# Attention output projection moved from float32 matmuls to split high/low float32r products, for both the projection weights and the head outputs

A Trainium2 kernel in raw Bass, reviewed for correctness before it was run.

## The reference

~~~python
import numpy as np
import jax
import jax.numpy as jnp
def _softmax(x, axis=-1):
    return jax.nn.softmax(x, axis=axis)
def _gelu(x):
    return jax.nn.gelu(x, approximate=True)
def _silu(x):
    return jax.nn.silu(x)
def _sigmoid(x):
    return jax.nn.sigmoid(x)
def _layernorm(x, axis=-1, eps=1e-05):
    m = jnp.mean(x, axis=axis, keepdims=True)
    v = jnp.var(x, axis=axis, keepdims=True)
    return (x - m) / jnp.sqrt(v + eps)
def _scatter_add(tgt, idx, src, axis=0):
    return tgt.at[idx].add(src)
def _segment_sum(src, seg, n):
    return jax.ops.segment_sum(src, seg, n)
kernel_name = 'mk_prb_d1_jaxref_r8_ee417d'
def setup_inputs(seed: int=0):
    np.random.seed(seed)
    _w = jnp.asarray
    def _L0_attn_setup():
        import jax, jax.numpy as jnp
        import numpy as np
        import math
        B, T, E, H, DQ, NB, MAXLEN = (4, 128, 128, 16, 64, 10, 128)
        NEG = -1000000000.0
        def _attn_forward(X, Wq, bq, Wk, Wv, Wproj, bproj, Wr, br, b_nd):
            b, t, e = X.shape
            maxlen = b_nd.shape[1]
            nb = b_nd.shape[0]
            h = H
            dq = Wq.shape[1] // h
            Q = (X @ Wq + bq).reshape(b, t, h, dq).transpose(0, 2, 1, 3)
            K = (X @ Wk).reshape(b, t, h, dq).transpose(0, 2, 1, 3)
            V = (X @ Wv).reshape(b, t, h, dq).transpose(0, 2, 1, 3)
            R = (X @ Wr + br).reshape(b, t, h, nb).transpose(0, 2, 1, 3)
            d = jnp.arange(t)[:, None] - jnp.arange(t)[None, :]
            valid = (d >= 0) & (d < maxlen)
            bias = jnp.where(valid, 0.0, NEG).astype(jnp.float32)
            D_ntT = jnp.where(valid[None, :, :], b_nd[:, jnp.clip(d, 0, maxlen - 1)], 0.0)
            extra = jnp.einsum('bhtn,ntp->bhtp', R, D_ntT)
            logits = jnp.einsum('bhtd,bhpd->bhtp', Q, K) / math.sqrt(dq) + bias + extra
            W = jax.nn.softmax(logits, axis=-1)
            A = jnp.einsum('bhtp,bhpd->bhtd', W, V)
            A = A.transpose(0, 2, 1, 3).reshape(b, t, h * dq)
            return A @ Wproj + bproj
        key = jax.random.key(seed)
        k = jax.random.split(key, 10)
        X = jax.random.normal(k[0], (B, T, E), jnp.float32)
        Wq = jax.random.normal(k[1], (E, H * DQ), jnp.float32) * (0.1 / math.sqrt(E))
        bq = jnp.zeros((H * DQ,), jnp.float32)
        Wk = jax.random.normal(k[2], (E, H * DQ), jnp.float32) * (0.2 / math.sqrt(E))
        Wv = jax.random.normal(k[3], (E, H * DQ), jnp.float32) * (1.0 / math.sqrt(E))
        Wproj = jax.random.normal(k[4], (H * DQ, E), jnp.float32) * (1.0 / math.sqrt(H * DQ))
        bproj = jnp.zeros((E,), jnp.float32)
        Wr = jax.random.normal(k[5], (E, H * NB), jnp.float32) * (0.1 / math.sqrt(E))
        br = jnp.zeros((H * NB,), jnp.float32)
        b_nd = jax.random.normal(k[6], (NB, MAXLEN), jnp.float32) * 0.2
        return dict(X=X, Wq=Wq, bq=bq, Wk=Wk, Wv=Wv, Wproj=Wproj, bproj=bproj, Wr=Wr, br=br, b_nd=b_nd)
    _L0_attn_in = _L0_attn_setup()
    def _L0_ffn_setup():
        import jax, jax.numpy as jnp
        import numpy as np
        TOP_K = 2
        key = jax.random.key(seed)
        ks = jax.random.split(key, 6)
        B, T, H, E, F = (2, 256, 128, 8, 512)
        s = 0.02
        return {'hidden_states': jax.random.normal(ks[0], (B, T, H), dtype=jnp.float32), 'router_w': jax.random.normal(ks[1], (E, H), dtype=jnp.float32) * s, 'w1': jax.random.normal(ks[2], (E, F, H), dtype=jnp.float32) * s, 'b1': jax.random.normal(ks[3], (E, F), dtype=jnp.float32) * s, 'w2': jax.random.normal(ks[4], (E, H, F), dtype=jnp.float32) * s, 'b2': jax.random.normal(ks[5], (E, H), dtype=jnp.float32) * s}
    _L0_ffn_in = _L0_ffn_setup()
    _d = {'L0_attn_X': _L0_attn_in['X'], 'L0_attn_Wq': _L0_attn_in['Wq'], 'L0_attn_bq': _L0_attn_in['bq'], 'L0_attn_Wk': _L0_attn_in['Wk'], 'L0_attn_Wv': _L0_attn_in['Wv'], 'L0_attn_Wproj': _L0_attn_in['Wproj'], 'L0_attn_bproj': _L0_attn_in['bproj'], 'L0_attn_Wr': _L0_attn_in['Wr'], 'L0_attn_br': _L0_attn_in['br'], 'L0_attn_b_nd': _L0_attn_in['b_nd'], 'L0_ffn_router_w': _L0_ffn_in['router_w'], 'L0_ffn_w1': _L0_ffn_in['w1'], 'L0_ffn_b1': _L0_ffn_in['b1'], 'L0_ffn_w2': _L0_ffn_in['w2'], 'L0_ffn_b2': _L0_ffn_in['b2']}
    _x0 = _d['L0_attn_X']
    _d['L0_attn_X'] = jax.random.normal(jax.random.fold_in(jax.random.key(seed), 1), (32, 256, 128), dtype=_x0.dtype)
    del _x0
    return _d
def reference(L0_attn_X, L0_attn_Wq, L0_attn_bq, L0_attn_Wk, L0_attn_Wv, L0_attn_Wproj, L0_attn_bproj, L0_attn_Wr, L0_attn_br, L0_attn_b_nd, L0_ffn_router_w, L0_ffn_w1, L0_ffn_b1, L0_ffn_w2, L0_ffn_b2):
    def _L0_attn_ref(X, Wq, bq, Wk, Wv, Wproj, bproj, Wr, br, b_nd):
        import jax, jax.numpy as jnp
        import numpy as np
        import math
        B, T, E, H, DQ, NB, MAXLEN = (4, 128, 128, 16, 64, 10, 128)
        NEG = -1000000000.0
        def _attn_forward(X, Wq, bq, Wk, Wv, Wproj, bproj, Wr, br, b_nd):
            b, t, e = X.shape
            maxlen = b_nd.shape[1]
            nb = b_nd.shape[0]
            h = H
            dq = Wq.shape[1] // h
            Q = (X @ Wq + bq).reshape(b, t, h, dq).transpose(0, 2, 1, 3)
            K = (X @ Wk).reshape(b, t, h, dq).transpose(0, 2, 1, 3)
            V = (X @ Wv).reshape(b, t, h, dq).transpose(0, 2, 1, 3)
            R = (X @ Wr + br).reshape(b, t, h, nb).transpose(0, 2, 1, 3)
            d = jnp.arange(t)[:, None] - jnp.arange(t)[None, :]
            valid = (d >= 0) & (d < maxlen)
            bias = jnp.where(valid, 0.0, NEG).astype(jnp.float32)
            D_ntT = jnp.where(valid[None, :, :], b_nd[:, jnp.clip(d, 0, maxlen - 1)], 0.0)
            extra = jnp.einsum('bhtn,ntp->bhtp', R, D_ntT)
            logits = jnp.einsum('bhtd,bhpd->bhtp', Q, K) / math.sqrt(dq) + bias + extra
            W = jax.nn.softmax(logits, axis=-1)
            A = jnp.einsum('bhtp,bhpd->bhtd', W, V)
            A = A.transpose(0, 2, 1, 3).reshape(b, t, h * dq)
            return A @ Wproj + bproj
        return _attn_forward(X, Wq, bq, Wk, Wv, Wproj, bproj, Wr, br, b_nd)
    def _L0_ffn_ref(hidden_states, router_w, w1, b1, w2, b2):
        import jax, jax.numpy as jnp
        import numpy as np
        TOP_K = 2
        x = hidden_states
        router_logits = jnp.einsum('bth,eh->bte', x, router_w)
        topk_values, topk_indices = jax.lax.top_k(router_logits, TOP_K)
        topk_weights = jax.nn.softmax(topk_values.astype(jnp.float32), axis=-1).astype(x.dtype)
        h1 = jnp.einsum('bth,efh->btef', x, w1) + b1
        h1 = jax.nn.gelu(h1, approximate=False)
        expert_outputs = jnp.einsum('btef,ehf->bteh', h1, w2) + b2
        gather_idx = topk_indices[..., None]
        topk_expert_outputs = jnp.take_along_axis(expert_outputs, gather_idx, axis=2)
        mixed_output = jnp.sum(topk_expert_outputs * topk_weights[..., None], axis=2)
        return mixed_output
    x = L0_attn_X
    xn = _layernorm(x, axis=-1)
    x = x + _L0_attn_ref(xn, L0_attn_Wq, L0_attn_bq, L0_attn_Wk, L0_attn_Wv, L0_attn_Wproj, L0_attn_bproj, L0_attn_Wr, L0_attn_br, L0_attn_b_nd) + _L0_ffn_ref(xn, L0_ffn_router_w, L0_ffn_w1, L0_ffn_b1, L0_ffn_w2, L0_ffn_b2)
    return x
_drawn_inputs = setup_inputs
def setup_inputs(seed=0):
    import zlib
    import numpy as np
    out = dict(_drawn_inputs(seed))
    spreads = {'L0_attn_bq': (0.0, 0.8), 'L0_attn_bproj': (0.0, 0.1), 'L0_attn_br': (0.0, 0.8)}
    factors = {'L0_attn_Wq': 8.0,
     'L0_attn_Wk': 8.0,
     'L0_attn_Wr': 6.967,
     'L0_attn_b_nd': 4.653,
     'L0_ffn_b1': 8.0,
     'L0_ffn_b2': 3.954}
    for name, (base, spread) in spreads.items():
        noise = np.random.default_rng([zlib.crc32(name.encode()), seed]).standard_normal(out[name].shape)
        drawn = base * np.exp(spread * noise) if base else spread * noise
        out[name] = jnp.asarray(drawn.astype(out[name].dtype))
    for name, factor in factors.items():
        out[name] = (out[name] * factor).astype(out[name].dtype)
    return out
~~~

## The kernel before

This version passed the check below.

Parts that the change does not touch are left out, as marked.

~~~python
from contextlib import ExitStack
import concourse.bass as bass
from concourse import mybir
ALU = mybir.AluOpType
ACT = mybir.ActivationFunctionType
AX_X = mybir.AxisListType.X
F32 = mybir.dt.float32
F32R = mybir.dt.float32r
U32 = mybir.dt.uint32
I32 = mybir.dt.int32
P = 128
BANK = 512
NEG = -1.0e9
BIG = 3.0e38
EPS = 1e-5
def at(start, size):
    return slice(start, start + size) if isinstance(start, int) else bass.ds(start, size)
def here(i, h, heads, start):
    return heads if h >= 0 else not isinstance(i, int) or i > start
def wait_from(engine, semaphore, value):
    if not isinstance(value, int) or value > 0:
        engine.wait_ge(semaphore, value)
# ... lines 23 to 29 left out
def build(nc, X, Wq, bq, Wk, Wv, Wproj, bproj, Wr, br, b_nd, router_w, w1, b1, w2, b2, out):
    B, T, E = X.shape
    NB, WIN = b_nd.shape
    H = Wr.shape[1] // NB
    DQ = Wq.shape[1] // H
    NX, FF, _ = w1.shape
    TILES = B * T // P
    PAIRS = H // 2
    QUADS = H // 4
    FC = FF // P
    BLOCKS = B * T // BANK
    PER = BANK // P
    TOP = 2
    PLACES = (TOP * B * T - NX) // BANK + NX
    HALF = B // 2
    GROUPS = H // PER
    RS = 3 * PER * NB
    SCALE = 1.0 / float(DQ) ** 0.5
    PB = 8
    LB = 4
    ROWS_AHEAD = 4
    assert E == P and WIN == P and T == 2 * P and 2 * DQ == P and FC == 4 and NX == 8 and H == 16
    ctx = ExitStack()
    with ctx:
# ... lines 54 to 61 left out
        def sem(name):
            return ctx.enter_context(nc.semaphore(name))
        acc = sb("acc", [P, TILES, E])
        xnT = sb("xnT", [P, B * T])
        wqk_hi = sb("wqk_hi", [P, 2, H * DQ], F32R)
        wqk_lo = sb("wqk_lo", [P, 2, H * DQ], F32R)
        wr_hi = sb("wr_hi", [P, GROUPS * RS], F32R)
        wr_lo = sb("wr_lo", [P, GROUPS * RS], F32R)
        basis = sb("basis", [RS, BANK], F32R)
        minus_low = sb("minus_low", [P, 1])
        one = sb("one", [P, 1])
        wv_hi = sb("wv_hi", [P, H * DQ], F32R)
        wv_lo = sb("wv_lo", [P, H * DQ], F32R)
        wproj = sb("wproj", [P, PAIRS, E])
        ident = sb("ident", [P, P])
        brev = sb("brev", [NB, WIN])
        place = sb("place", [P, TILES, TOP], U32)
        wtop = sb("wtop", [P, TILES, TOP])
        owner = sb("owner", [1, PLACES + 1], U32)
        shared = top[0]
        ROW1, ROW2 = 2 * FF + FC, FF + E
        w1s = sb("w1s", [P, NX, ROW1], F32R)
        w2s = sb("w2s", [P, NX, ROW2])
# ... lines 85 to 129 left out
        lgT = sb("lgT", [NX, BANK])
        rw_r = sb("rw_r", [NX, E])
        b_r = sb("b_r", [NB, WIN])
        brev_hi = sb("brev_hi", [NB, WIN], F32R)
        brev_lo = sb("brev_lo", [NB, WIN], F32R)
        bT = sb("bT", [P, NB])
        b1_r = sb("b1_r", [NX * FC, P])
        br_bc = sb("br_bc", [P, H * NB])
        flip = sb("flip", [P, P])
        assert top[0] <= shared + NX * ROW1 * 4, (top[0] - shared, NX * ROW1 * 4)
        top[0] = shared
        w1b = sb("w1b", [P, 2, ROW1], F32R)
        w2b = sb("w2b", [P, 2, ROW2])
        placed = sb("placed", [P, ROWS_AHEAD, PER, E])
        xb_hi = sb("xb_hi", [P, 2, BANK], F32R)
        xb_lo = sb("xb_lo", [P, 2, BANK], F32R)
        hid = sb("hid", [P, 2, FC, BANK])
        experts_end = top[0]
        top[0] = shared
# ... lines 149 to 154 left out
        r_raw = sb("r_raw", [RS, 2, BANK])
        r_hi = sb("r_hi", [RS, 2, BANK], F32R)
        qk = sb("qk", [P, 2, 2, T])
        low = sb("low", [P, LB, 2])
        prob = sb("prob", [P, PB, 2 * P])
        total = sb("total", [P, PB, 2])
        inv = sb("inv", [P, PB, 2])
        yrow_at = top[0]
        probT = sb("probT", [P, 4, 3 * P])
        headT = sb("headT", [P, 2, T])
        xrow = sb("xrow", [P, PER, E])
        yget = sb("yget", [P, PER, TOP, E])
        at_now = sb("at_now", [P, PER, TOP], U32)
        assert top[0] - PER * TOP * 4 - (TOP + 1) * PER * E * 4 >= experts_end
        attention_end = top[0]
        top[0] = yrow_at
        assert yrow_at >= experts_end
        yrow = sb("yrow", [P, 2, PER, E])
        assert top[0] <= yrow_at + 4 * 3 * P * 4
# ... lines 174 to 182 left out
        ps = ctx.enter_context(nc.psum_tensor("ps", [P, 8, BANK], F32))
        ROW = 2 * P
        skew = nc.dram_tensor("skew", [2 * H * P * ROW], F32)
        xn_d = nc.dram_tensor("xn_d", [B * T, E], F32)
        x_place = nc.dram_tensor("x_place", [PLACES * BANK, E], F32)
        y_place = nc.dram_tensor("y_place", [PLACES * BANK, E], F32)
        w1_d = nc.dram_tensor("w1_d", [NX, P, ROW1], F32)
        w2_d = nc.dram_tensor("w2_d", [NX, P, ROW2], F32)
# ... lines 191 to 201 left out
        var_ready = sem("var_ready")
        std_ready = sem("std_ready")
        rstd_ready = sem("rstd_ready")
        route_chain = sem("route_chain")
        prep_made = sem("prep_made")
        prep_high = sem("prep_high")
        prep_low = sem("prep_low")
        wv_split = sem("wv_split")
        wr_split = sem("wr_split")
        brev_split = sem("brev_split")
        basis_zero = sem("basis_zero")
        basis_in = sem("basis_in")
        mask_made = sem("mask_made")
        xn_made = sem("xn_made")
        xnT_psum = sem("xnT_psum")
        xnT_made = sem("xnT_made")
        lgT_psum = sem("lgT_psum")
        lgT_made = sem("lgT_made")
        lg_psum = sem("lg_psum")
# ... lines 221 to 267 left out
        skew_out = [sem(f"skew_out{n}") for n in range(2)]
        skew_in = [sem(f"skew_in{u}") for u in range(2 * GROUPS)]
        logit_made = sem("logit_made")
        prob_made = sem("prob_made")
        inv_made = sem("inv_made")
        norm_made = sem("norm_made")
        pT_psum = sem("pT_psum")
        pT_made = sem("pT_made")
        head_psum = sem("head_psum")
        head_made = sem("head_made")
        out_psum = sem("out_psum")
        attn_added = sem("attn_added")
        out_done = sem("out_done")
        PREP = [("w2", NX, False), ("small", 3, False), ("brev", 1, False), ("w1", NX, True)]
        FIRST, SPLITS_BEFORE = {}, []
        n = s = 0
        for name, count, split in PREP:
            FIRST[name] = n
            for _ in range(count):
# ... lines 287 to 289 left out
        PREP_GROUPS, PREP_SPLITS = n, s
        RING = 4
        XT_BANK, LGT_BANK, LG_BANK = (4, 5), 6, 7
        H_BANK, Y_BANK, XB_BANK = (0, 1, 2, 3), (4, 5), (7, 6)
        S_BANK, PT_BANK, KEY_BANK, HEAD_BANK, MISC_BANK = (0, 1), (2, 3), 4, 5, (6, 7)
        QK_MEAN_BANK, WV_MEAN_BANK, WR_MEAN_BANK = (4, 5, 6, 7), (4, 5), 6
        UNITS = [(0, 0, "v", 0, 0, 0), (0, 1, "g", 3, 0, 0), (1, 0, "r", 0, 0, 1), (1, 1, "g", 3, 1, 0),
# ... lines 297 to 299 left out
        UNITS_FINAL = [unit for unit in UNITS if not unit[5]]
        START = [("r", 0, 0), ("r", 1, 0)] + [("g", g, t) for g in range(3) for t in range(2)]
        POSITIONS_OWN = [(g, t) for _, _, kind, g, t, ahead in UNITS if kind == "g" and not ahead]
        POSITIONS_AHEAD = [(g, t) for _, _, kind, g, t, ahead in UNITS if kind == "g" and ahead]
        LAG = 4
        MOVES = (2, 3, 3, 4, 5, 6, 6, 7)
        MOVES_FINAL = (1, 1, 2, 2, 3, 3, 4, 4)
        ADDS = (1, 2)
# ... lines 308 to 318 left out
        BLOCKS_FIRST = 3
        BLOCK_TURNS = (PLACES - BLOCKS_FIRST - 2) // ROWS_AHEAD
# ... lines 321 to 325 left out
        def _(sp):
# ... lines 327 to 334 left out
            sp.dma_start(b1_r[:, :], b1.rearrange("e (c f) -> (e c) f", c=FC)).then_inc(small_in, 16)
            sp.dma_start(bq_bc[:, :], bq.partition_broadcast(P)).then_inc(small_in, 16)
            sp.dma_start(br_bc[:, :], br.partition_broadcast(P)).then_inc(small_in, 16)
            sp.dma_start(bproj_bc[:, :], bproj.partition_broadcast(P)).then_inc(small_in, 16)
            sp.dma_start(w2s[:, :, FF:ROW2], b2.partition_broadcast(P)).then_inc(small_in, 16)
            sp.dma_start(wqk_r[:, 0, :], Wq).then_inc(attn_in, 16)
            sp.dma_start(wqk_r[:, 1, :], Wk).then_inc(attn_in, 16)
            sp.dma_start(wr_r[:, :], Wr).then_inc(attn_in, 16)
            sp.dma_start(wv_r[:, :], Wv).then_inc(attn_in, 16)
            sp.dma_start(wproj[:, :, :], Wproj.rearrange("(k d) e -> d k e", d=P)).then_inc(attn_in, 16)
            sp.wait_ge(prep_made, FIRST["small"])
            sp.dma_start(stage[:, :, :], w1.rearrange("e (c f) h -> f (e c) h", c=FC)).then_inc(w1_in, 16)
            sp.wait_ge(fill_made, 1)
            sp.dma_start(skew_rows(0, 0, H, P, P, ROW),
                         fill[:, :].unsqueeze(1).broadcast_to([P, H, P])).then_inc(filled, 16)
            sp.wait_ge(prep_high, FIRST["small"])
            sp.wait_ge(small_in, 112)
            sp.dma_start(w2_d[:, :, :].rearrange("e p c -> p e c"), w2s[:, :, :]).then_inc(w_stored, 16)
            xn_v = xn_d[:, :].rearrange("(u p) e -> p u e", p=P)
# ... lines 354 to 387 left out
            def read_unit(i, g, t):
                wait_apart(sp, skew_out[t], (i * GROUPS + g + 1) * 16 * (t + 1), filled)
                wait_apart(sp, logit_made, i * PAIRS + 2 * (g + 1) - PAIRS, filled)
                dst, src = extra[:, PER * g:PER * g + PER, t * P:(t + 1) * P], skew_rows(t, PER * g, PER, P - 1, P, ROW - 1)
                sp.dma_start(dst, src).then_inc(skew_in[2 * g + t], 16)
# ... lines 393 to 435 left out
            def experts(b, u, v):
# ... lines 437 to 440 left out
                if not isinstance(b, int) or b > 0:
                    second_weights(b, u, None)
                    block_out(b - 1, 1 - u, None)
            sp.wait_ge(logit_made, HALF * PAIRS)
            first_weights(0, 0, 0)
            second_weights(0, 0, 0)
# ... lines 447 to 475 left out
        def _(pool):
# ... lines 477 to 503 left out
            pool.wait_ge(wv_split, 1)
            nc.gpsimd.tensor_tensor(wv_lo[:, :], wv_r[:, :], wv_hi[:, :].bitcast(F32), ALU.subtract).then_inc(wv_split, 1)
            pool.wait_ge(small_in, 112)
            with pool.Fori(0, BLOCKS) as k:
# ... lines 508 to 518 left out
            def split_q(i, par):
# ... lines 520 to 524 left out
                nc.gpsimd.tensor_tensor(xq_lo[:, par, :], xq[:, :], xq_hi[:, par, :].bitcast(F32),
                                        ALU.subtract).then_inc(xq_made, 1)
            def round_weights(seq, k):
                wait_apart(pool, r_copied, 2 * seq + (k + 1), const_made)
# ... lines 529 to 538 left out
            def sequence(i, par, way, start, heads=True, more=True):
                moves = MOVES_FINAL if way is FORTH and not more else MOVES
                for j in range(PAIRS if heads else LAG):
                    if j == 0 and heads and more:
                        wait_apart(pool, s_psum, i * PAIRS, const_made)
                        split_q(i + 1, 1 - par)
                    pair = j - 1
                    if here(i, pair, heads, start):
                        wait_apart(pool, inv_made, i * PAIRS + pair + 1, const_made)
                        for h in (2 * pair % PB, 2 * pair % PB + 1):
                            nc.gpsimd.tensor_scalar(prob[:, h, 0:P], prob[:, h, 0:P], inv[:, h, 0:1], 1.0,
# ... lines 550 to 572 left out
            FORTH, BACK = "forth", "back"
            pool.wait_ge(xnT_made, 1)
            for s0, way in ((0, FORTH), (HALF, BACK)):
                s1 = s0 + HALF
                if way is BACK:
                    pool.wait_ge(s_psum, HALF * PAIRS)
                split_q(s0, 0)
                for k in range(2):
# ... lines 581 to 592 left out
        def _(act):
            def prep_copy(g, dst, src, scale=1.0):
                act.wait_ge(prep_made, g + 1)
                nc.scalar.activation(dst, src, ACT.Copy, scale=scale).then_inc(prep_high, 1)
            def bank(g, parts=P, cols=BANK):
# ... lines 598 to 600 left out
                prep_copy(g + e, w2s[:, e, 0:FF], bank(g + e))
            g = FIRST["small"]
            prep_copy(g, rwT[:, :], bank(g, P, NX))
            prep_copy(g + 1, bT[:, :], bank(g + 1, P, NB))
            prep_copy(g + 2, b1T[:, :], bank(g + 2, P, NX * FC))
            prep_copy(FIRST["brev"], brev[:, :], bank(FIRST["brev"], NB, WIN), -1.0)
            for w, scale in enumerate((1.0, -SCALE)):
                act.wait_ge(qk_centred, 3 if w == 0 else 5)
                nc.scalar.activation(wqk_hi[:, w, :], wqk_r[:, w, :], ACT.Copy, scale=scale).then_inc(qk_high, 1)
            act.wait_ge(var_ready, 1)
            nc.scalar.activation(std[:, :], var[:, :], ACT.Sqrt).then_inc(std_ready, 1)
            for k in range(2):
                act.wait_ge(xnT_psum, k + 1)
                nc.scalar.copy(xnT[:, k * BANK:(k + 1) * BANK], ps[:, XT_BANK[k % 2], :]).then_inc(xnT_made, 1)
            with act.Fori(1, BLOCKS // 2) as kk:
                for u in range(2):
                    act.wait_ge(xnT_psum, 2 * kk + (u + 1))
                    nc.scalar.copy(xnT[:, at((2 * kk + u) * BANK, BANK)],
                                   ps[:, XT_BANK[u], :]).then_inc(xnT_made, 1)
            for u in range(2):
                act.wait_ge(xn_out[u], BLOCKS // 2 * 16)
            for e in range(NX):
                prep_copy(FIRST["w1"] + e, w1s[:, e, 0:FF], bank(FIRST["w1"] + e))
            act.wait_ge(route, 1)
            nc.scalar.activation(ex[:, :], m2[:, :], ACT.Exp).then_inc(route_exp, 1)
            def values(count, b, seq, half, tile):
                act.wait_ge(misc_psum, count + 1)
                wait_from(act, head_psum, (seq - 1) * QUADS + (half + 1) * QUADS // 2)
                nc.scalar.copy(val[:, tile, half * BANK:(half + 1) * BANK], ps[:, b, :]).then_inc(val_made, 1)
            def weights(count, b, seq, k):
                act.wait_ge(misc_psum, count + 1)
                wait_from(act, r_made, 2 * seq + (k - 1))
                nc.scalar.copy(r_raw[:, k, :], ps[0:RS, b, :]).then_inc(r_copied, 1)
            def positions(count, b, seq, g):
                act.wait_ge(misc_psum, count + 1)
                wait_from(act, skew_out[1], (seq * GROUPS + g) * 32)
                nc.scalar.copy(gst[:, 1, :], ps[:, b, :]).then_inc(g_made[1], 1)
            def unit(count, b, kind, k, t, seq):
                if kind == "v":
# ... lines 640 to 642 left out
                elif t == 1:
                    positions(count, b, seq, k)
            def keys(i, pair):
                act.wait_ge(key_psum, i * PAIRS + pair + 1)
                wait_from(act, s_psum, i * PAIRS + pair - 1)
                nc.scalar.copy(qk[:, pair % 2, :, :].rearrange("p n k -> p (n k)"),
                               ps[:, KEY_BANK, :]).then_inc(key_made, 1)
            def sequence(i, start, heads=True, more=True):
                for j in range(PAIRS if heads else LAG):
# ... lines 652 to 655 left out
                    if heads:
                        for t, (a, b) in enumerate(((0, P), (P, 2 * P))):
                            act.wait_ge(logit0_made if t == 0 else logit_made, i * PAIRS + (j + 1))
                            for h in (2 * j, 2 * j + 1):
                                if t == 0:
                                    wait_from(act, pT_psum, i * H + (h + 1 - PB))
                                ins = nc.scalar.activation(prob[:, h % PB, a:b], logit[:, h % LB, a:b], ACT.Exp,
                                                           scale=-1.0, bias=low[:, h % LB, t:t + 1],
                                                           accum_out=total[:, h % PB, t:t + 1])
                        ins.then_inc(prob_made, 1)
                    for n, kind, k, t, ahead in units_at(j, 1, more) if heads else []:
                        unit(len(START) + i * len(UNITS) + n, MISC_BANK[n % 2], kind, k, t, i + ahead)
                    if j % 2 == 0 and here(i, j - 4, heads, start):
                        quad = (j - 4) // 2
                        act.wait_ge(head_psum, i * QUADS + (quad + 1))
                        wait_from(act, out_psum, i * QUADS + quad)
                        nc.scalar.copy(headT[:, :, :].rearrange("p n t -> p (n t)"),
                                       ps[:, HEAD_BANK, :]).then_inc(head_made, 1)
            def experts(b, u, k):
                if not isinstance(b, int) or b + 1 < PLACES:
                    high_part(b + 1, 1 - u)
                for c in range(FC):
                    if c == 0:
                        wait_from(act, y_psum, b - 1)
                        act.wait_ge(w1b_in[u], 16 * k + 16)
                    act.wait_ge(hid_psum, b * FC + c + 1)
                    nc.scalar.activation(hid[:, u, c, :], ps[:, H_BANK[c], :], ACT.Gelu,
                                         bias=w1b[:, u, 2 * FF + c:2 * FF + c + 1].bitcast(F32)).then_inc(hid_made, 1)
            def high_part(b, u):
                act.wait_ge(xb_psum, b + 1)
                wait_from(act, hid_psum, (b - 1) * FC)
                nc.scalar.copy(xb_hi[:, u, :], ps[:, XB_BANK[u], :]).then_inc(xb_high, 1)
            for s0 in (0, HALF):
                s1 = s0 + HALF
# ... lines 690 to 708 left out
        def _(dve):
# ... lines 710 to 714 left out
            GRP = 8
# ... lines 716 to 734 left out
            for k in range(2):
                cols = slice(k * BANK, (k + 1) * BANK)
                nc.vector.tensor_tensor(bq_bc[:, cols], bq_bc[:, cols], ps[:, QK_MEAN_BANK[k], :],
                                        ALU.subtract).then_inc(qk_centred, 1)
            dve.wait_ge(qk_centred, 2)
            nc.vector.scalar_tensor_tensor(out=wqk_r[:, 0, :], in0=bq_bc[:, :], scalar=1.0 / E, in1=wqk_r[:, 0, :],
# ... lines 741 to 751 left out
            nc.vector.tensor_tensor(br_bc[:, :], br_bc[:, :], ps[:, WR_MEAN_BANK, 0:H * NB],
                                    ALU.subtract).then_inc(centred, 1)
            dve.wait_ge(centred, 3)
            nc.vector.scalar_tensor_tensor(out=wr_r[:, :], in0=br_bc[:, :], scalar=1.0 / E, in1=wr_r[:, :],
                                           op0=ALU.mult, op1=ALU.add).then_inc(centred, 1)
            dve.wait_ge(centred, 4)
            def low_part(g, dst, hi, src, scale):
                dve.wait_ge(prep_high, g + 1)
                nc.vector.scalar_tensor_tensor(out=dst, in0=src, scalar=scale, in1=hi, op0=ALU.mult,
                                               op1=ALU.subtract).then_inc(prep_low, 1)
            for w, scale in enumerate((1.0, -SCALE)):
                dve.wait_ge(qk_high, w + 1)
                nc.vector.scalar_tensor_tensor(out=wqk_lo[:, w, :], in0=wqk_r[:, w, :], scalar=scale,
                                               in1=wqk_hi[:, w, :].bitcast(F32), op0=ALU.mult,
                                               op1=ALU.subtract).then_inc(qk_low, 1)
            dve.wait_ge(attn_in, 80)
            parts = [P, GROUPS, 3, PER * NB]
            wr_v = wr_r[:, :].rearrange("p (g c) -> p g c", g=GROUPS).unsqueeze(2).broadcast_to(parts)
            hi_v, lo_v = (w[:, :].rearrange("p (g s c) -> p g s c", g=GROUPS, s=3) for w in (wr_hi, wr_lo))
            dve.wait_ge(prep_high, FIRST["brev"] + 1)
            nc.vector.tensor_copy(hi_v, wr_v).then_inc(wr_split, 1)
            nc.vector.tensor_copy(brev_hi[:, :], brev[:, :]).then_inc(brev_split, 1)
            dve.wait_ge(wr_split, 1)
            nc.vector.tensor_tensor(lo_v, wr_v, hi_v.bitcast(F32), ALU.subtract).then_inc(wr_split, 1)
            dve.wait_ge(brev_split, 1)
            nc.vector.tensor_tensor(brev_lo[:, :], brev[:, :], brev_hi[:, :].bitcast(F32), ALU.subtract
                                    ).then_inc(brev_split, 1)
            dve.wait_ge(std_ready, 1)
            nc.vector.reciprocal(rstd[:, :], std[:, :]).then_inc(rstd_ready, 1)
            dve.wait_ge(rstd_ready, 1)
            def norm_block(k, u, half):
                wait_from(dve, xnT_psum, k - 1)
                wait_from(dve, xn_out[u], half * 16)
                for n in range(PER):
                    ins = nc.vector.tensor_scalar(
                        xn[:, u, n, :], acc[:, at(PER * k + n, 1), :].rearrange("p a b -> p (a b)"),
                        mean[:, at(PER * k + n, 1)], rstd[:, at(PER * k + n, 1)],
# ... lines 789 to 841 left out
            link(nc.vector.tensor_tensor(one2[:, :, :], one2[:, :, :], over(r1), ALU.is_equal))
            nc.vector.tensor_tensor(m2[:, :], m2[:, :], m1[:, :], ALU.subtract).then_inc(route, 1)
            link(nc.vector.tensor_tensor(chosen[:, :, :], one1[:, :, :], one2[:, :, :], ALU.add))
            src, d = chosen, 1
# ... lines 846 to 900 left out
            def copy_probs(i, h):
                dve.wait_ge(pT_psum, i * H + h + 1)
                wait_from(dve, head_psum, i * QUADS + h // 4)
                nc.vector.tensor_tensor(probT[:, h % 4, 0:2 * P], ps[:, PT_BANK[h % 2], 0:2 * P], keep[:, 0:2 * P], ALU.mult)
                nc.vector.tensor_tensor(probT[:, h % 4, 2 * P:], ps[:, PT_BANK[h % 2], P:2 * P], keep[:, 2 * P:],
                                        ALU.mult).then_inc(pT_made, 1)
            def sequence(i, start, heads=True, more=True):
                for j in range(PAIRS if heads else LAG):
                    pair = j - 1
                    if here(i, pair, heads, start):
                        h = 2 * pair % PB
                        dve.wait_ge(prob_made, i * PAIRS + pair + 1)
                        wait_from(dve, norm_made, 2 * (i * H + 2 * pair + 2 - PB))
                        nc.vector.reciprocal(inv[:, h:h + 2, :], total[:, h:h + 2, :]).then_inc(inv_made, 1)
                    if heads:
                        if j % 2 == 0:
                            wait_apart(dve, skew_in[j], (i + 1) * 16, const_made)
                            dve.wait_ge(skew_in[j + 1], (i + 1) * 16)
                        wait_apart(dve, s_psum, i * PAIRS + j + 1, const_made)
                        wait_apart(dve, prob_made, i * PAIRS + j + 1 - LB // 2, const_made)
                        for t, (a, b) in enumerate(((0, P), (P, 2 * P))):
                            if t == 1:
                                nc.vector.copy_predicated(ps[:, 0:2, P:2 * P], upto[:, :].bitcast(U32).unsqueeze(1).broadcast_to([P, 2, P]),
                                                          ps[:, 0:2, 2 * P:3 * P]).then_inc(logit_merged, 1)
                                wait_apart(dve, logit_merged, i * PAIRS + j + 1, const_made)
                            for n in range(2):
                                h = 2 * j + n
# ... lines 928 to 939 left out
                        if t == 0:
                            positions(len(START) + i * len(UNITS) + n, MISC_BANK[n % 2], i + ahead, k)
                    if here(i, j - 2, heads, start):
                        copy_probs(i, 2 * (j - 2) + 1)
                    for n, kind, k, t, ahead in units_at(j, 0, more) if heads else []:
                        if kind == "r":
                            weights(i + 1, k)
                    if j in ADDS and start == HALF and here(i, -1, heads, start) and heads:
                        add_rows(i - HALF - 1, ADDS.index(j), i - 1)
            def add_heads(i, quad):
                dve.wait_ge(out_psum, i * QUADS + (quad + 1))
                wait_from(dve, attn_added, i * QUADS + quad)
                seq = i if quad >= 0 else i - 1
                x = acc[:, at(2 * seq, 2), :]
                nc.vector.tensor_tensor(x, ps[:, HEAD_BANK, 0:2 * E].rearrange("p (t e) -> p t e", t=2), x,
                                        ALU.add).then_inc(attn_added, 1)
            def add_rows(n, k, done):
                if k == 0:
                    wait_from(dve, fetched, (n + 1) * (PER * TOP * 16))
                    dve.wait_ge(attn_added, QUADS * done)
                else:
                    dve.wait_ge(added, TOP * n + 1)
# ... lines 962 to 967 left out
            def low_x(b, u):
                dve.wait_ge(xb_high, b + 1)
                wait_from(dve, hid_psum, (b - 1) * FC)
                nc.vector.tensor_tensor(xb_lo[:, u, :], ps[:, XB_BANK[u], :], xb_hi[:, u, :].bitcast(F32),
                                        ALU.subtract).then_inc(xb_low, 1)
            def block_y(b, u, k):
                dve.wait_ge(y_psum, b + 1)
# ... lines 975 to 1009 left out
        def _(pe):
# ... lines 1011 to 1019 left out
            for e in range(NX):
                b = room(FIRST["w2"] + e)
                for c in range(FC):
                    mm = nc.tensor.transpose(ps[:, b, c * P:(c + 1) * P], stage[:, FC * e + c, :], ident[:, :])
                mm.then_inc(prep_made, 1)
            pe.wait_ge(small_in, 112)
            for k, (src, rows, cols) in enumerate(((rw_r, NX, E), (b_r, NB, WIN), (b1_r, NX * FC, P))):
                b = room(FIRST["small"] + k)
                nc.tensor.transpose(ps[0:cols, b, 0:rows], src[:, :], ident[0:rows, 0:rows]).then_inc(prep_made, 1)
            b = room(FIRST["brev"])
            pe.wait_ge(prep_high, FIRST["small"] + 2)
            nc.tensor.matmul(ps[0:NB, b, 0:WIN], bT[:, :], flip[:, :], start=True, stop=True).then_inc(prep_made, 1)
            pe.wait_ge(attn_in, 80)
            for w in range(2):
                for k in range(2):
# ... lines 1035 to 1044 left out
            def turn(k, u):
                pe.wait_ge(xn_made, k + 1)
                wait_from(pe, xnT_made, k - 1)
                for n in range(PER):
                    mm = nc.tensor.transpose(ps[:, XT_BANK[u], n * P:(n + 1) * P], xn[:, u, n, :], ident[:, :])
                mm.then_inc(xnT_psum, 1)
            def router(k):
                pe.wait_ge(xnT_made, k + 1)
# ... lines 1053 to 1055 left out
            def router_back(k):
                wait_apart(pe, lgT_made, k + 1, const_made)
                wait_apart(pe, lg_made, k, const_made)
                for n in range(PER):
                    mm = nc.tensor.transpose(ps[:, LG_BANK, n * NX:(n + 1) * NX], lgT[:, n * P:(n + 1) * P],
                                             ident[0:NX, 0:NX])
                mm.then_inc(lg_psum, 1)
            pe.wait_ge(prep_high, FIRST["small"] + 1)
            turn(0, 0)
# ... lines 1065 to 1084 left out
            pe.wait_ge(prep_low, PREP_SPLITS)
            def product(dst, parts, start=True, stop=True):
                (a_hi, a_lo), (b_hi, b_lo) = parts
                nc.tensor.matmul(dst, a_hi, b_hi, start=start, stop=False)
# ... lines 1089 to 1095 left out
            def turn_x(b, v, turn):
                if isinstance(b, int) and b == 1:
                    pe.wait_ge(attn_added, HALF * QUADS)
                pe.wait_ge(rows_in[v], 16 * turn + 16)
                wait_from(pe, xb_low, b - 1)
                for t in range(PER):
                    mm = nc.tensor.transpose(ps[:, XB_BANK[v % 2], t * P:(t + 1) * P], placed[:, v, t, :], ident[:, :])
                mm.then_inc(xb_psum, 1)
            def expert_in(b, u, k):
                pe.wait_ge(w1b_in[u], 16 * k + 16)
# ... lines 1106 to 1111 left out
            def expert_out(b, u, k):
# ... lines 1113 to 1115 left out
                for t in range(PER):
                    for c in range(FC):
                        mm = nc.tensor.matmul(ps[:, Y_BANK[u], t * P:(t + 1) * P], hid[:, u, c, t * P:(t + 1) * P],
                                              w2b[:, u, c * P:(c + 1) * P], start=(c == 0), stop=(c == FC - 1))
                mm.then_inc(y_psum, 1)
            def experts(b, u, k, v, turn):
                if not isinstance(b, int) or b + 1 < PLACES:
# ... lines 1123 to 1130 left out
            def unit(b, kind, n, tile, seq, par):
# ... lines 1132 to 1142 left out
                else:
                    pe.wait_ge(r_made, 2 * seq + (n // 2 + 1))
                    a = n % 2 * T + tile * P
                    mm = nc.tensor.matmul(ps[:, b, :], rT[:, n // 2, a:a + P], basis[:, :],
                                          start=True, stop=True)
                mm.then_inc(misc_psum, 1)
            def units(i, par, slot, place, more):
                table = UNITS if more else UNITS_FINAL
                for n, kind, k, t, ahead in units_at(slot, place, more):
# ... lines 1152 to 1156 left out
                    unit(MISC_BANK[n % 2], kind, k, t, i + ahead, par if not ahead else 1 - par)
            def keys(i, par, pair):
                wait_from(pe, key_made, i * PAIRS + pair)
                cols = slice(pair * P, (pair + 1) * P)
                for w in range(2):
                    mm = product(ps[:, KEY_BANK, w * T:(w + 1) * T],
                                 ((wqk_hi[:, w, cols], wqk_lo[:, w, cols]), (xq_hi[:, par, :], xq_lo[:, par, :])))
                mm.then_inc(key_psum, 1)
            def turn_probs(i, h):
                pe.wait_ge(norm_made, 2 * (i * H + h + 1))
                wait_from(pe, pT_made, i * H + h - 1)
                for n in range(2):
                    mm = nc.tensor.transpose(ps[:, PT_BANK[h % 2], n * P:(n + 1) * P],
                                             prob[:, h % PB, n * P:(n + 1) * P], ident[:, :])
                mm.then_inc(pT_psum, 1)
            def logits(i, pair):
                pe.wait_ge(key_made, i * PAIRS + pair + 1)
                wait_from(pe, logit_made, i * PAIRS + pair)
                for q, k, cols in ((slice(P, T), slice(0, T), slice(P, 3 * P)), (slice(0, P), slice(0, P), slice(0, P))):
                    for n in range(2):
                        rows = slice(DQ * n, DQ * n + DQ)
                        mm = nc.tensor.matmul(ps[:, S_BANK[n], cols], qk[rows, pair % 2, 0, q],
                                              qk[rows, pair % 2, 1, k], start=True, stop=True)
                mm.then_inc(s_psum, 1)
            def values(i, quad):
                h = 4 * quad + 3
                if quad == 0:
# ... lines 1184 to 1186 left out
                pe.wait_ge(pT_made, i * H + h + 1)
                wait_from(pe, attn_added, i * QUADS + quad)
                for pair in range(2):
                    for s in range(2):
                        q = slice(pair * T, (pair + 1) * T) if s == 0 else slice(pair * T + P, (pair + 1) * T)
                        p = slice(0, T) if s == 0 else slice(T, 3 * P)
                        for n in range(2):
                            hh = h - 3 + 2 * pair + n
                            v = hh % H * DQ
                            mm = nc.tensor.matmul(ps[DQ * n:DQ * n + DQ, HEAD_BANK, q],
                                                  val[:, s, v:v + DQ], probT[:, hh % 4, p],
                                                  start=(s == 0), stop=(s == 1), skip_group_check=True)
                mm.then_inc(head_psum, 1)
            def outputs(i, quad):
                pe.wait_ge(head_made, i * QUADS + (quad + 1))
                for t in range(2):
                    for pair in range(2):
                        mm = nc.tensor.matmul(ps[:, HEAD_BANK, t * E:(t + 1) * E],
                                              headT[:, pair, t * P:(t + 1) * P],
                                              wproj[:, (2 * quad + pair) % PAIRS, :],
                                              start=(pair == 0), stop=(pair == 1))
                mm.then_inc(out_psum, 1)
            def sequence(i, par, start, heads=True, more=True):
                for j in range(PAIRS if heads else LAG):
                    if heads and (j + 1 < PAIRS or more):
                        keys(i if j + 1 < PAIRS else i + 1, par if j + 1 < PAIRS else 1 - par, (j + 1) % PAIRS)
                    if heads:
                        units(i, par, j, 0, more)
                        logits(i, j)
                    if j % 2 == 0 and here(i, j - 4, heads, start):
# ... lines 1217 to 1251 left out
_INS = ['L0_attn_X', 'L0_attn_Wq', 'L0_attn_bq', 'L0_attn_Wk', 'L0_attn_Wv', 'L0_attn_Wproj', 'L0_attn_bproj',
        'L0_attn_Wr', 'L0_attn_br', 'L0_attn_b_nd', 'L0_ffn_router_w', 'L0_ffn_w1', 'L0_ffn_b1', 'L0_ffn_w2', 'L0_ffn_b2']
_OUTS = [((32, 256, 128), 'float32')]
def kernel(**inputs):
# ... lines 1256 to 1261 left out
    for name in _INS:
        a = _np.ascontiguousarray(inputs[name])
        arrays[f"in_{name}_dram"] = a
        args.append(nc.dram_tensor(f"in_{name}_dram", a.shape, _mybir.dt.from_np(a.dtype), kind="ExternalInput").ap())
    for i, (shape, dtype) in enumerate(_OUTS):
        dt = _mybir.dt.from_np(_np.dtype(dtype))
        args.append(nc.dram_tensor(f"out_{i}_dram", shape, dt, kind="ExternalOutput").ap())
# ... lines 1269 to 1273 left out
~~~

## The change

The output projection stops using plain float32 operands. `Wproj` is loaded into the staging tile `wproj_r` and split once into `wproj_hi` and `wproj_lo`. Each quad of head outputs in PSUM is split into `head_hi` by ScalarE and `head_lo` by VectorE. `outputs` then calls the existing three-term `product` helper on these float32r pairs, which keeps close to float32 accuracy at the faster matmul dtype. The raw weights borrow space inside the `w1s` region, so their lifetime ends before `w1s` is filled.

~~~diff
--- before.py
+++ after.py
@@ -71,9 +71,10 @@
         minus_low = sb("minus_low", [P, 1])
         one = sb("one", [P, 1])
         wv_hi = sb("wv_hi", [P, H * DQ], F32R)
         wv_lo = sb("wv_lo", [P, H * DQ], F32R)
-        wproj = sb("wproj", [P, PAIRS, E])
+        wproj_hi = sb("wproj_hi", [P, PAIRS, E], F32R)
+        wproj_lo = sb("wproj_lo", [P, PAIRS, E], F32R)
         ident = sb("ident", [P, P])
         brev = sb("brev", [NB, WIN])
         place = sb("place", [P, TILES, TOP], U32)
         wtop = sb("wtop", [P, TILES, TOP])
@@ -135,8 +136,9 @@
         bT = sb("bT", [P, NB])
         b1_r = sb("b1_r", [NX * FC, P])
         br_bc = sb("br_bc", [P, H * NB])
         flip = sb("flip", [P, P])
+        wproj_r = sb("wproj_r", [P, PAIRS, E])
         assert top[0] <= shared + NX * ROW1 * 4, (top[0] - shared, NX * ROW1 * 4)
         top[0] = shared
         w1b = sb("w1b", [P, 2, ROW1], F32R)
         w2b = sb("w2b", [P, 2, ROW2])
@@ -160,9 +162,10 @@
         total = sb("total", [P, PB, 2])
         inv = sb("inv", [P, PB, 2])
         yrow_at = top[0]
         probT = sb("probT", [P, 4, 3 * P])
-        headT = sb("headT", [P, 2, T])
+        head_hi = sb("head_hi", [P, 2, T], F32R)
+        head_lo = sb("head_lo", [P, 2, T], F32R)
         xrow = sb("xrow", [P, PER, E])
         yget = sb("yget", [P, PER, TOP, E])
         at_now = sb("at_now", [P, PER, TOP], U32)
         assert top[0] - PER * TOP * 4 - (TOP + 1) * PER * E * 4 >= experts_end
@@ -207,8 +210,9 @@
         prep_high = sem("prep_high")
         prep_low = sem("prep_low")
         wv_split = sem("wv_split")
         wr_split = sem("wr_split")
+        wproj_split = sem("wproj_split")
         brev_split = sem("brev_split")
         basis_zero = sem("basis_zero")
         basis_in = sem("basis_in")
         mask_made = sem("mask_made")
@@ -273,9 +277,10 @@
         norm_made = sem("norm_made")
         pT_psum = sem("pT_psum")
         pT_made = sem("pT_made")
         head_psum = sem("head_psum")
-        head_made = sem("head_made")
+        head_high = sem("head_high")
+        head_low = sem("head_low")
         out_psum = sem("out_psum")
         attn_added = sem("attn_added")
         out_done = sem("out_done")
         PREP = [("w2", NX, False), ("small", 3, False), ("brev", 1, False), ("w1", NX, True)]
@@ -340,9 +345,9 @@
             sp.dma_start(wqk_r[:, 0, :], Wq).then_inc(attn_in, 16)
             sp.dma_start(wqk_r[:, 1, :], Wk).then_inc(attn_in, 16)
             sp.dma_start(wr_r[:, :], Wr).then_inc(attn_in, 16)
             sp.dma_start(wv_r[:, :], Wv).then_inc(attn_in, 16)
-            sp.dma_start(wproj[:, :, :], Wproj.rearrange("(k d) e -> d k e", d=P)).then_inc(attn_in, 16)
+            sp.dma_start(wproj_r[:, :, :], Wproj.rearrange("(k d) e -> d k e", d=P)).then_inc(attn_in, 16)
             sp.wait_ge(prep_made, FIRST["small"])
             sp.dma_start(stage[:, :, :], w1.rearrange("e (c f) h -> f (e c) h", c=FC)).then_inc(w1_in, 16)
             sp.wait_ge(fill_made, 1)
             sp.dma_start(skew_rows(0, 0, H, P, P, ROW),
@@ -606,8 +611,9 @@
             prep_copy(FIRST["brev"], brev[:, :], bank(FIRST["brev"], NB, WIN), -1.0)
             for w, scale in enumerate((1.0, -SCALE)):
                 act.wait_ge(qk_centred, 3 if w == 0 else 5)
                 nc.scalar.activation(wqk_hi[:, w, :], wqk_r[:, w, :], ACT.Copy, scale=scale).then_inc(qk_high, 1)
+            nc.scalar.copy(wproj_hi[:, :, :], wproj_r[:, :, :]).then_inc(wproj_split, 1)
             act.wait_ge(var_ready, 1)
             nc.scalar.activation(std[:, :], var[:, :], ACT.Sqrt).then_inc(std_ready, 1)
             for k in range(2):
                 act.wait_ge(xnT_psum, k + 1)
@@ -618,8 +624,9 @@
                     nc.scalar.copy(xnT[:, at((2 * kk + u) * BANK, BANK)],
                                    ps[:, XT_BANK[u], :]).then_inc(xnT_made, 1)
             for u in range(2):
                 act.wait_ge(xn_out[u], BLOCKS // 2 * 16)
+            act.wait_ge(wproj_split, 2)
             for e in range(NX):
                 prep_copy(FIRST["w1"] + e, w1s[:, e, 0:FF], bank(FIRST["w1"] + e))
             act.wait_ge(route, 1)
             nc.scalar.activation(ex[:, :], m2[:, :], ACT.Exp).then_inc(route_exp, 1)
@@ -668,10 +675,10 @@
                     if j % 2 == 0 and here(i, j - 4, heads, start):
                         quad = (j - 4) // 2
                         act.wait_ge(head_psum, i * QUADS + (quad + 1))
                         wait_from(act, out_psum, i * QUADS + quad)
-                        nc.scalar.copy(headT[:, :, :].rearrange("p n t -> p (n t)"),
-                                       ps[:, HEAD_BANK, :]).then_inc(head_made, 1)
+                        nc.scalar.copy(head_hi[:, :, :].rearrange("p n t -> p (n t)"),
+                                       ps[:, HEAD_BANK, :]).then_inc(head_high, 1)
             def experts(b, u, k):
                 if not isinstance(b, int) or b + 1 < PLACES:
                     high_part(b + 1, 1 - u)
                 for c in range(FC):
@@ -775,8 +782,11 @@
             nc.vector.tensor_tensor(lo_v, wr_v, hi_v.bitcast(F32), ALU.subtract).then_inc(wr_split, 1)
             dve.wait_ge(brev_split, 1)
             nc.vector.tensor_tensor(brev_lo[:, :], brev[:, :], brev_hi[:, :].bitcast(F32), ALU.subtract
                                     ).then_inc(brev_split, 1)
+            dve.wait_ge(wproj_split, 1)
+            nc.vector.tensor_tensor(wproj_lo[:, :, :], wproj_r[:, :, :], wproj_hi[:, :, :].bitcast(F32), ALU.subtract
+                                    ).then_inc(wproj_split, 1)
             dve.wait_ge(std_ready, 1)
             nc.vector.reciprocal(rstd[:, :], std[:, :]).then_inc(rstd_ready, 1)
             dve.wait_ge(rstd_ready, 1)
             def norm_block(k, u, half):
@@ -911,8 +921,10 @@
                         h = 2 * pair % PB
                         dve.wait_ge(prob_made, i * PAIRS + pair + 1)
                         wait_from(dve, norm_made, 2 * (i * H + 2 * pair + 2 - PB))
                         nc.vector.reciprocal(inv[:, h:h + 2, :], total[:, h:h + 2, :]).then_inc(inv_made, 1)
+                    if j % 2 == 1 and here(i, j - 5, heads, start):
+                        low_heads(i, (j - 5) // 2)
                     if heads:
                         if j % 2 == 0:
                             wait_apart(dve, skew_in[j], (i + 1) * 16, const_made)
                             dve.wait_ge(skew_in[j + 1], (i + 1) * 16)
@@ -945,8 +957,14 @@
                         if kind == "r":
                             weights(i + 1, k)
                     if j in ADDS and start == HALF and here(i, -1, heads, start) and heads:
                         add_rows(i - HALF - 1, ADDS.index(j), i - 1)
+            def low_heads(i, quad):
+                dve.wait_ge(head_high, i * QUADS + (quad + 1))
+                wait_from(dve, out_psum, i * QUADS + quad)
+                nc.vector.tensor_tensor(head_lo[:, :, :].rearrange("p n t -> p (n t)"), ps[:, HEAD_BANK, :],
+                                        head_hi[:, :, :].bitcast(F32).rearrange("p n t -> p (n t)"),
+                                        ALU.subtract).then_inc(head_low, 1)
             def add_heads(i, quad):
                 dve.wait_ge(out_psum, i * QUADS + (quad + 1))
                 wait_from(dve, attn_added, i * QUADS + quad)
                 seq = i if quad >= 0 else i - 1
@@ -1197,15 +1215,16 @@
                                                   val[:, s, v:v + DQ], probT[:, hh % 4, p],
                                                   start=(s == 0), stop=(s == 1), skip_group_check=True)
                 mm.then_inc(head_psum, 1)
             def outputs(i, quad):
-                pe.wait_ge(head_made, i * QUADS + (quad + 1))
+                pe.wait_ge(head_low, i * QUADS + (quad + 1))
                 for t in range(2):
+                    rows = slice(t * P, (t + 1) * P)
                     for pair in range(2):
-                        mm = nc.tensor.matmul(ps[:, HEAD_BANK, t * E:(t + 1) * E],
-                                              headT[:, pair, t * P:(t + 1) * P],
-                                              wproj[:, (2 * quad + pair) % PAIRS, :],
-                                              start=(pair == 0), stop=(pair == 1))
+                        k = (2 * quad + pair) % PAIRS
+                        mm = product(ps[:, HEAD_BANK, t * E:(t + 1) * E], ((head_hi[:, pair, rows], head_lo[:, pair, rows]),
+                                                                          (wproj_hi[:, k, :], wproj_lo[:, k, :])),
+                                     start=(pair == 0), stop=(pair == 1))
                 mm.then_inc(out_psum, 1)
             def sequence(i, par, start, heads=True, more=True):
                 for j in range(PAIRS if heads else LAG):
                     if heads and (j + 1 < PAIRS or more):
~~~

## The check

The check is the build for the chip, then a run in the instruction-level simulator with its race detector on. The run must end, and the outputs must be finite and agree with the reference within bounds. The ways it can end:

A. it passes
B. a data race: two accesses to the same memory (SBUF, PSUM or DRAM) that nothing orders, a PSUM bank conflict among them
C. a semaphore race: a wait that different increments can meet, or an increment or clear that is not ordered with a wait and can change what the wait sees
D. deadlock or hang: instructions wait on each other for ever, whether the build finds the cycle, the simulator stops, or the run times out
E. NaN or inf turns up in an output or on the way
F. wrong values: finite, but they differ from the reference by more than the check allows
G. a read of memory that was never written or still holds another tile's data, or an access out of bounds
H. the build refuses the kernel: no space, an operand or instruction that the hardware rules do not allow, or a check of the builder such as low-precision accumulation
I. the chip stops the program with an error

## The review, before the run

**Loading and splitting Wproj.** The DMA still brings `attn_in` to 80. ScalarE has no direct wait on it before `nc.scalar.copy(wproj_hi...)`, but it has passed `qk_centred` 3 and 5. VectorE raises those from means that PE computes after `pe.wait_ge(attn_in, 80)`, so the order is transitive. `wproj_split` goes to 1 by ScalarE and to 2 by VectorE, which first waits for 1. Neither wait can be met by the wrong increment.

There is no cycle here. The ScalarE copy comes before its wait on `var_ready`. VectorE's `wproj_lo` comes before its wait on `std_ready`.

**Reuse of `wproj_r`.** It lies inside the first `NX * ROW1 * 4` = 32,896 bytes of the shared area, under `w1s`. ScalarE writes `w1s` only after `act.wait_ge(wproj_split, 2)`, which covers both readers. The low parts follow `prep_high`. The writer of the four b1 columns per expert is not shown, so that order is inferred. Attention buffers over the same bytes already had to follow the store of `w1s`.

**HEAD_BANK (bank 5).**
- PE `values` writes it, and ScalarE waits on `head_psum` and copies it to `head_hi`.
- VectorE waits on `head_high` before it reads the bank, so the two readers never overlap. The Trainium skill's "PSUM — Partial Sum Buffer" counts read against read in one bank and quadrant as a collision, so this wait matters.
- PE overwrites columns 0:256 only after `pe.wait_ge(head_low, ...)`.
- The next `values` waits on `attn_added`.

**`head_hi` and `head_lo`, single buffers.** Both writers wait for `out_psum >= i*QUADS + quad`, so PE has finished the previous quad. VectorE's earlier read of `head_hi` is covered because `out_psum` depends on `head_low`.

**Counts.** ScalarE copies at even j with quad (j-4)//2: -2, -1, 0, 1 at j = 0, 2, 4, 6. VectorE splits at odd j with (j-5)//2: the same quads at j = 1, 3, 5, 7. `here` agrees for both: h is negative for the first two quads and nonnegative for the last two. The tail with LAG = 4 covers j = 1 and 3, hence quads -2 and -1. Totals are 4 per sequence for `head_high`, `head_low` and `out_psum`.

**Deadlock.** At odd step j, `low_heads` waits for the end of ScalarE step j-1. That needs VectorE logits j-1, and probability copies up to head 2(j-1)-5, made by step j-2. It also needs the previous quad's `add_heads`. All of these lie earlier in VectorE's program.

`add_heads` is not shown in place. The visible top of the loop excludes it, so it must sit later in the step. The four-step tail implies odd steps, hence after `low_heads`. PE's `outputs` call is also hidden. At an odd step it is safe. At an even step before `turn_probs` it would close a cycle with `copy_probs`. The four-step tail fits odd steps.

**Matmul groups.** `start=(pair == 0)` and `stop=(pair == 1)` are passed to `product`, giving six matmuls per t. The t = 1 start clears the bank's written-bits only after t = 0 is complete. The stationary and moving roles are unchanged. N = 128 is the smallest float32r product visible here, but nothing shown forbids it.

**Types and numerics.** Every operand is written as F32R by a rounding instruction. `low_heads` takes one PSUM and one SBUF input. The kept terms are hi·hi and the two cross terms, as elsewhere in this kernel, so values should stay well within bounds.

**Space.** Persistent storage grows by 4,096 bytes, the attention layout by a further 2,048, and the preparation area by 4,096 under an explicit assert. `yrow` still fits over `probT` (4,096 against 6,144 bytes). Relative to `shared`, `head_lo` takes the place that `xrow` had. Some preparation allocations are hidden, so the assert cannot be recomputed.

**Least trusted place:** the hidden placement of `outputs` against `low_heads`, then the size assert over `wproj_r`.

A 84%, B 4%, C 1%, D 4%, E 0.5%, F 1.5%, G 0.5%, H 4%, I 0.5%.

Forecast: A

## The result

The version passed the check. It also gave the right result on a Trainium2 chip.

## Why

**The head outputs now have two readers.** In the old code only ScalarE read the head outputs from `HEAD_BANK` (bank 5), and one semaphore, `head_made`, followed its copy; VectorE read the bank only later, in `add_heads`, after `out_psum`. Now ScalarE copies the bank to `head_hi` and VectorE subtracts from the same bank.

In code order, ScalarE's copy ends with `.then_inc(head_high, 1)`. VectorE's `low_heads` opens with `dve.wait_ge(head_high, i * QUADS + (quad + 1))`. That one wait makes `head_hi` complete before it is read and keeps the two PSUM readers apart. The Trainium skill's "PSUM — Partial Sum Buffer" says that two different engines reading one bank and quadrant at once collide.

PE then writes columns 0 to 255 of the same bank, after `pe.wait_ge(head_low, i * QUADS + (quad + 1))`. Had `outputs` waited on `head_high`, PE could have overwritten the bank and read `head_lo` while VectorE was still working (not run).

**Single buffers.** `head_hi` and `head_lo` have one copy each. ScalarE rewrites `head_hi` only after `wait_from(act, out_psum, i * QUADS + quad)`. `out_psum` comes from products that waited for `head_low`, so it covers PE's reads and also VectorE's read of `head_hi`.

**Counts.** ScalarE works at even j on quad (j-4)//2: -2, -1, 0, 1. VectorE works at odd j on (j-5)//2: the same four. The guards `here(i, j - 4, heads, start)` and `here(i, j - 5, heads, start)` have matching signs at matching quads. A tail of four steps gives both engines quads -2 and -1. With `HALF` = 16, the first half ends at 64 on both semaphores, which is where i = 16 resumes. Using j - 4 in place of j - 5 for both the guard and the quad in the VectorE lines would give j = 3 the argument -1, floored to quad -1, and j = 5 the argument 1, floored to quad 0. Quads and signs would still agree, so this form has some slack.

**No cycle.** The waiter is `low_heads` at odd step j. The holder is ScalarE's copy at step j-1, which waits for `head_psum`. PE's `values` for that quad needs `pT_made` through head 2j-7, copied by VectorE at step j-2, before the waiter in VectorE's program. It also needs the previous quad's `attn_added`. The exact steps of `outputs` and `add_heads` cannot be read in the lines shown; the completed run shows only that they form no cycle.

**The weights.** `wproj_split` counts ScalarE's copy as 1 and VectorE's subtraction as 2. VectorE waits for 1, and ScalarE waits for 2 before `prep_copy(FIRST["w1"] + e, w1s[:, e, 0:FF], ...)` overwrites the region that holds `wproj_r`. A wait for 1 there would have dropped the explicit order between VectorE's read and that overwrite (not run). There is no cycle, since the subtraction precedes `dve.wait_ge(std_ready, 1)` and ScalarE's copy precedes `act.wait_ge(var_ready, 1)`.

**Numbers.** For each t, `start=(pair == 0)` and `stop=(pair == 1)` make one accumulation group over both pairs. A default `start=True` on the second pair would have discarded the first pair's sum (not run). The group for t = 0 is finished when t = 1 clears the bank's written-bits, so its data stay.

**Not settled.** The body of `product` is printed only up to its hi·hi term; the description of the change calls it three-term, and that the other two terms are the cross terms is inferred. The margin against the bound is not given. No run leaves out a wait, so which waits are strictly needed is argued from the code alone. In particular, `wait_from(dve, out_psum, ...)` in `low_heads` looks implied by `head_high`.

## On a chip

The right result on a Trainium2 chip supports the simulator's verdict, but one run does not cover every timing of the three engines on bank 5; the skill page "PSUM — Partial Sum Buffer" says that colliding accesses are not arbitrated on silicon, and that near the edge of an overlap wrong data can come without an error. The code's `head_high` and `head_low` waits keep out the overlaps that the second reader of the head outputs could bring; the waits on `head_psum`, `out_psum` and `attn_added` order the other accesses. Nothing shown gives the speed of the new version.

## The review in hindsight

The forecast was right. The deciding step was the walk over `HEAD_BANK`: "VectorE waits on `head_high` before it reads the bank, so the two readers never overlap", followed by PE's wait on `head_low`. Together with the quad counts for even and odd j, this closed the race and the miscount. The deadlock argument was also sound as far as the printed lines go: it traced `low_heads` back to probability copies made by step j-2, and it marked the places of `outputs` and `add_heads` as hidden.

The count "six matmuls per t" follows from the three-term `product` that the description of the change names. "The kept terms are hi·hi and the two cross terms" fits that description, but only the first matmul of `product` is printed, so the identity of the other two terms is an inference. The size assert over `wproj_r` was rightly left as unverifiable; the build settled it.

## What to carry to other kernels

When one reader of a PSUM bank becomes two on different engines, chain them: the second waits for the first, and the next writer waits for the last. Even two reads of one bank and quadrant collide on this chip when two engines make them at the same time. For single buffers, check that the semaphore guarding reuse is raised after every reader, directly or through the chain. When the new step sits at a shifted loop index, list the indices of both engines, tail included, and compare the totals.
